# Two macaron transformer stages: routed feed-forward layers around attention, sixteen sequences

A Trainium2 kernel in raw Bass, and a series of changes to it. Each change is traced through the code, then its result is given.

The kernel runs six phases, with a feed-forward phase on each side of an attention phase, and each phase goes over 16 tiles of 512 tokens. In `attention1` every head takes one step: PE computes scores once in `pass1` for the row maximum and again, shifted, in `pass2`, the Activation engine exponentiates into a two-slot `prob`, and the Vector and Pool engines form the low parts that `values` multiplies. `pass1` runs `AHEAD` = 5 heads in front through PSUM banks 0 and 1, `pass2` uses banks 2 to 5, the outputs use bank 6, and bank 7 (`MISC`) serves all small products in turn. Each engine works through its own queue, and semaphores that count up over tiles, groups, heads and blocks order the engines against each other.

## The inputs

The reference program's inputs, by name, type and shape:

~~~text
L0_attn_x: float32 [16, 512, 128]
L0_attn_qkv_w: float32 [128, 128]
L0_attn_temp: float32 [16, 1]
L0_attn_out_w: float32 [128, 128]
L0_attn_out_b: float32 [128]
L0_ffn_W1: float32 [4, 128, 512]
L0_ffn_b1: float32 [4, 512]
L0_ffn_W2: float32 [4, 512, 128]
L0_ffn_b2: float32 [4, 128]
L0_ffn_Wg: float32 [128, 4]
L0_ffn_bg: float32 [4]
L1_attn_w_qkv: float32 [128, 384]
L1_attn_w_proj: float32 [128, 128]
L1_attn_b_proj: float32 [128]
L1_ffn_expert_sel: float32 [32, 128]
L1_ffn_keys: float32 [32, 128, 64]
L1_ffn_values: float32 [32, 64, 128]
~~~

## The kernel

This version passes the check below. Parts that the changes do not touch are left out, as marked.

~~~python
from contextlib import ExitStack
import numpy as np
import concourse.bass as bass
from concourse import mybir
ALU = mybir.AluOpType
ACT = mybir.ActivationFunctionType
AXX = mybir.AxisListType.X
F32 = mybir.dt.float32
F32R = mybir.dt.float32r
BF16 = mybir.dt.bfloat16
FP16 = mybir.dt.float16
P = 128
D = 128
BATCH, SEQ = 16, 512
BLK = SEQ // P
TILES = BATCH
PAIRS = TILES // 2
HEADS, HD = 16, 8
E0, FF0 = 4, 512
FB0 = FF0 // P
E1, FF1 = 32, 64
FB1 = E1 * FF1 // P
PER1 = P // FF1
TOP1 = 4
LEAD = 3
BIG = 3.0e38
LN_EPS = 1e-5
GROUPS, HPG = 4, 4
VC = 3 * HD + 1
SCALE = HD ** -0.5
POOL_FB = (2, 5, 8, 11, 14)
POOL_KB = 2
AHEAD = 5
EARLY = 3
FIRST = (0, 0, TILES, 0, 0, TILES)
KIND = (0, 1, 0, 3, 4, 3)
HP = 2
# ... lines 38 to 84 left out
def macaron(nc, x_in, w, const, out):
    whole = ExitStack()
    with whole:
        def sem(name):
            return whole.enter_context(nc.semaphore(name))
        def persistent(name, shape, dt=F32):
            return whole.enter_context(nc.sbuf_tensor(name, shape, dt))
        ps = whole.enter_context(nc.psum_tensor("ps", [P, 8, 512], F32))
# ... lines 93 to 109 left out
        def early_sb(name, shape, dt=F32):
            return early.enter_context(nc.sbuf_tensor(name, shape, dt))
# ... lines 112 to 132 left out
        with ExitStack() as once_own:
            bias_f = once_own.enter_context(nc.sbuf_tensor("bias_f", [P, 2, 512], F32))
            bias_p = once_own.enter_context(nc.sbuf_tensor("bias_p", [P, 3, 2, 512], BF16))
            bias_r = once_own.enter_context(nc.sbuf_tensor("bias_r", [P, 2, 2, 512], F32))
        ffn0_own = ExitStack()
        def ffn0_sb(name, shape, dt=F32):
            return ffn0_own.enter_context(nc.sbuf_tensor(name, shape, dt))
# ... lines 140 to 145 left out
        def att0_sb(name, shape, dt=F32):
            return att0_own.enter_context(nc.sbuf_tensor(name, shape, dt))
# ... lines 148 to 164 left out
        def ffn1_memory():
            with ExitStack() as own:
                def sb(name, shape, dt=F32):
                    return own.enter_context(nc.sbuf_tensor(name, shape, dt))
# ... lines 169 to 180 left out
        def late_sb(name, shape, dt=F32):
            return late.enter_context(nc.sbuf_tensor(name, shape, dt))
# ... lines 183 to 197 left out
        with ExitStack() as once_own:
            stage_l = [once_own.enter_context(nc.sbuf_tensor(f"stage_l{b}", [P, 2048], F32)) for b in range(2)]
# ... lines 200 to 214 left out
        def sig(ph, name):
            ph = KIND[ph]
            if (ph, name) not in signals:
                signals[ph, name] = sem(f"{name}_{ph}")
            return signals[ph, name]
        class Chain:
            def __init__(self, eng, s, per_tile):
                self.eng, self.s, self.per, self.n, self.t = eng, s, per_tile, 0, 0
            def tile(self, t):
                assert self.n in (0, self.per), (self.n, self.per, self.s)
                self.t, self.n = t, 0
            def step(self, ins):
                self.n += 1
                return ins.then_inc(self.s, 1)
            def settle(self):
                self.eng.wait_ge(self.s, self.t * self.per + self.n)
            def settle_alone(self):
                pass_wait(self.eng, self.s, self.t * self.per + self.n)
        passed = {}
        def pass_wait(eng, s, value):
            if eng not in passed:
                passed[eng] = sem(f"passed{len(passed)}")
            eng.wait_ge(s, value)
            eng.sem_inc(passed[eng], 1)
# ... lines 239 to 246 left out
        def barrier(eng, n):
            eng.drain().then_inc(phase_end, 1)
            eng.wait_ge(phase_end, 4 * n)
        FFN0_PH, FFN1_PH = (0, 2), (3, 5)
        TR, SM = 0, 1
# ... lines 252 to 254 left out
        WT, SC, PT, PR, YA = 1, 2, 3, 4, 5
        PASS1, PASS2, OB, MISC = 0, 2, 6, 7
        def prob_hi(s):
            return prob[:, s].bitcast(BF16).rearrange("p b (n two) -> p b n two", two=2)[:, :, :, 1]
        def wide(bank, rows=P, dt=F32):
            v = ps[0:rows, bank, :]
            return v if dt == F32 else v.bitcast(dt)
        def rows4(bank):
            return ps[:, bank, :].rearrange("p (b n) -> p b n", b=BLK)
# ... lines 264 to 308 left out
        def _(pool):
# ... lines 310 to 315 left out
            def rstd_of(ph):
                def head(t, p):
                    ve = sig(ph, "var_eps")
                    pass_wait(pool, sig(ph, "meanvar"), t + 1)
                    pool.tensor_scalar(var_eps[:], meanvar[:, :, 1], LN_EPS, None, ALU.add).then_inc(ve, 1)
                    pool.wait_ge(ve, t + 1)
                    pool.tensor_tensor(rstd[:], var_eps[:], neg_half[:], ALU.pow).then_inc(sig(ph, "rstd"), 1)
# ... lines 323 to 342 left out
            for ph in (3, 4, 5):
# ... lines 344 to 349 left out
                else:
# ... lines 351 to 355 left out
                    def value_part(t, p, i):
# ... lines 357 to 359 left out
                        if i == 0:
                            vc.tile(t)
                            pass_wait(pool, sig(4, "v32"), t + 1)
                        part, cur = i // 2, [src, rest[0], rest[1]][i // 2]
                        for b in range(BLK):
# ... lines 365 to 373 left out
                    def step4(t, p, h, more):
                        n, q = t + 1, 1 - p
                        if h == 3 and more:
                            rstd_of(4)(n, q)
                        pool.wait_ge(sig(4, "prob"), t * 2 * HEADS + 2 * h + 2)
                        s, kb = h % HP, slice(BLK - POOL_KB, BLK)
                        pool.tensor_tensor(prob_lo[:, s, kb], prob[:, s, kb], prob_hi(s)[:, kb],
# ... lines 381 to 398 left out
        def _(act):
            def copy(o, i):
                return act.activation(o, i, ACT.Copy)
            def transposed(ph, t, p):
                act.wait_ge(sig(ph, "tr"), t + 1)
                copy(xnT[:], wide(TR)).then_inc(sig(ph, "xnT"), 1)
                copy(xnT_hl[p][:, 0, :], wide(TR)).then_inc(sig(ph, "x_hi"), 1)
            def ffn0(ph):
                def hot(t, p):
                    act.wait_ge(sig(ph, "hotT"), t + 1)
                    src = wide(SM, dt=BF16)[0:3 * E0, 512:1024]
                    copy(onehotT[p][0:3 * E0, :], src).then_inc(sig(ph, "onehotT"), 1)
                def head(t, p):
                    transposed(ph, t, p)
                    if ph == 0:
                        act.wait_ge(setup, 2)
                    hot(t, p)
# ... lines 416 to 428 left out
                def sigmoid(t, p):
                    act.wait_ge(sig(ph, "logit"), t + 1)
                    act.activation(m["sig"][:], m["logit"][:], ACT.Sigmoid).then_inc(sig(ph, "sigm"), 1)
                def gateT(t, p):
                    act.wait_ge(sig(ph, "gT"), t + 1)
                    copy(m["gateT"][p][0:3 * E1, :], wide(TR, dt=BF16)[0:3 * E1, 0:512])\
                        .then_inc(sig(ph, "gateT"), 1)
                def head(t, p):
                    transposed(ph, t, p)
                    sigmoid(t, p)
                    act.wait_ge(sig(ph, "zeroed"), 1 + FIRST[ph] // TILES)
                    gateT(t, p)
                def high(t, fb):
                    act.wait_ge(sig(ph, "m"), t * FB1 + fb + 1)
                    copy(m["hi"][:, fb % 4, :], m["m32"][:, fb % 4, :]).then_inc(sig(ph, "hi"), 1)
# ... lines 444 to 469 left out
                def second(t, p):
                    act.wait_ge(sig(ph, "piT"), t + 1)
                    copy(piT[:], wide(PT)).then_inc(sig(ph, "piT_sb"), 1)
                    act.wait_ge(sig(ph, "pi_rows"), t + 1)
                    act.activation(pi_rows[:], wide(PR), ACT.Copy, accum_out=pi_sum[:])\
                       .then_inc(sig(ph, "pi_sum"), 1)
                def body(t, p, more):
                    second(t, p)
                    if more:
                        head(t + 1, 1 - p)
                over_tiles(act, ph, head, body)
            def attention1():
                ph = 4
                one_row = small[:, 10:11]
                def queries(t, g, dst, name):
                    act.wait_ge(sig(ph, name), t * GROUPS + g + 1)
                    copy(dst, wide(MISC)).then_inc(sig(ph, name + "_sb"), 1)
                def key_pads(t, g):
                    act.wait_ge(sig(ph, "ks"), t * GROUPS + g + 1)
                    for j in range(HPG):
                        r = slice(32 * j, 32 * j + 32)
# ... lines 491 to 493 left out
                def head_a(t, p):
                    act.wait_ge(sig(ph, "tr"), t + 1)
                    copy(xnT[:], wide(MISC)).then_inc(sig(ph, "xnT"), 1)
                    copy(xnT_hl[p][:, 0, :], wide(MISC)).then_inc(sig(ph, "x_hi"), 1)
                def head_b(t, p):
                    act.wait_ge(sig(ph, "v"), t + 1)
                    copy(v32[:], rows4(MISC)).then_inc(sig(ph, "v32"), 1)
                def exps(t, h):
                    s = h % HP
                    for half in range(2):
                        act.wait_ge(sig(ph, "st"), t * 2 * HEADS + 2 * h + half + 1)
                        b0 = PASS2 + 2 * half
                        act.activation(prob[:, s, 2 * half:2 * half + 2, :], ps[:, b0:b0 + 2, :], ACT.Exp,
                                       scale=SCALE).then_inc(sig(ph, "prob"), 1)
                def project(t):
                    act.wait_ge(sig(ph, "oT"), t + 1)
                    copy(oT[:], wide(MISC)).then_inc(sig(ph, "oT_sb"), 1)
                def step(t, p, h, more, before=None):
                    n, q = t + 1, 1 - p
                    exps(t, h)
                    if h == 0:
                        key_pads(t, 2)
                    if h == 1:
                        queries(t, 2, q_st[:, 0, :], "qs")
                        if before is not None:
                            project(before)
                    if h == 3:
                        queries(t, 1, q_sh[:, 1, :], "qsh")
                    if h == 4:
                        key_pads(t, 3)
                        if more:
                            head_a(n, q)
                    if h == 5:
                        queries(t, 3, q_st[:, 1, :], "qs")
                        if more:
                            head_b(n, q)
                    if h == 7:
                        queries(t, 2, q_sh[:, 0, :], "qsh")
                    if h == 9 and more:
                        key_pads(n, 0)
                    if h == 10 and more:
                        queries(n, 0, q_st[:, 0, :], "qs")
                    if h == 11:
                        queries(t, 3, q_sh[:, 1, :], "qsh")
                    if h == 12 and more:
                        key_pads(n, 1)
                    if h == 13 and more:
                        queries(n, 1, q_st[:, 1, :], "qs")
                    if h == 15 and more:
                        queries(n, 0, q_sh[:, 0, :], "qsh")
# ... lines 544 to 554 left out
                def body(t, p, more):
                    for h in range(EARLY, HEADS):
                        step(t, p, h, more)
                    if more:
                        for h in range(EARLY):
                            step(t + 1, 1 - p, h, True, before=t)
                    else:
                        project(t)
# ... lines 563 to 576 left out
        def _(dve):
            def copy(o, i):
                return dve.tensor_copy(o, i)
            def sub(o, a, b):
                return dve.tensor_tensor(o, a, b, ALU.subtract)
# ... lines 582 to 592 left out
            def flat(ap):
                dims = "abcd"[:len(ap.shape) - 1]
                return ap if len(ap.shape) == 2 else ap.rearrange(f"p {' '.join(dims)} -> p ({' '.join(dims)})")
            def x_block(ph, t, b):
                return x[:, bass.ds((t - FIRST[ph]) * BLK + b, 1), :]
            def x_tile(ph, t):
                return x[:, bass.ds((t - FIRST[ph]) * BLK, BLK), :]
            def normalise(ph, t, part):
                if part == 0:
                    if ph > 0:
                        dve.wait_ge(sig(ph - 1, "x_done"), (t - FIRST[ph] + FIRST[ph - 1]) * 4 + 4)
                    for b in range(BLK):
                        last = dve.bn_stats(stats[:, b, :], x_block(ph, t, b))
                    last.then_inc(sig(ph, "stats"), 1)
                    pass_wait(dve, sig(ph, "stats"), t + 1)
                    for b in range(BLK):
                        last = dve.bn_aggr(meanvar[:, b, :], stats[:, b, :])
                    last.then_inc(sig(ph, "meanvar"), 1)
                else:
                    dve.wait_ge(sig(ph, "rstd"), t + 1)
                    for b in range(BLK):
                        last = dve.tensor_scalar(xn[:, b, :], x_block(ph, t, b),
                                                 meanvar[:, b, 0:1], rstd[:, b:b + 1],
                                                 ALU.subtract, ALU.mult)
                    last.then_inc(sig(ph, "xn"), 1)
            def x_low(ph, t, p):
                dve.wait_ge(sig(ph, "x_hi"), t + 1)
                sub(xnT_hl[p][:, 1, :], xnT[:], xnT_hl[p][:, 0, :].bitcast(F32)).then_inc(sig(ph, "x_lo"), 1)
            dve.wait_ge(consts, 16 * 16)
# ... lines 622 to 630 left out
            for k in range(2):
                once.step(dve.tensor_scalar(bias_r[:, 0, k], bias_p[:, 0, k], small[:, 3 * k:3 * k + 1], None,
                                            ALU.mult))
                once.settle()
# ... lines 635 to 638 left out
                once.step(dve.scalar_tensor_tensor(out=bias_m[:, k], in0=bias_p[:, 2, k],
                                                   scalar=small[:, 3 * k + 2:3 * k + 3],
                                                   in1=bias_r[:, 1, k], op0=ALU.mult, op1=ALU.add))
            once.step(dve.tensor_scalar(ones3[:], ones3[:], small[:, 11:12], None, ALU.add))
            once.step(dve.tensor_tensor(temp_ind[:], temp_b[:], small[:, 16:16 + HEADS], ALU.mult))
            unstage(0, (flat(sel_expert[:]),))
# ... lines 645 to 652 left out
            def ffn0(ph):
                rc = Chain(dve, sig(ph, "route_steps"), 8)
                ac = Chain(dve, sig(ph, "add_steps"), BLK * E0)
                def route(t, p):
                    rc.tile(t)
# ... lines 658 to 669 left out
                    rc.settle()
                    rc.step(dve.tensor_reduce(first[:], equal[:], AXX, ALU.max))
                    rc.settle()
                    rc.step(dve.tensor_tensor(logit[:], equal[:], first[:].unsqueeze(2).broadcast_to(bc),
                                              ALU.is_equal))
                    rc.settle()
                    rc.step(dve.tensor_scalar(half_hot[p][:], logit[:], 0.5, None, ALU.mult))
                    for k in range(3):
                        last = copy(onehot[:, :, E0 * k:E0 * k + E0], logit[:])
# ... lines 679 to 681 left out
                def masked(t, p, e):
                    dve.wait_ge(sig(ph, "mask"), t * E0 + e + 1)
                    dve.tensor_tensor(x_masked[p][:, e], xnT_hl[p][:].bitcast(F32),
                                      wide(MASK + e % 2).unsqueeze(1).broadcast_to([P, 2, SEQ]),
                                      ALU.mult).then_inc(sig(ph, "x_masked"), 1)
                def g_low(t, fb):
                    dve.wait_ge(sig(ph, "g_hi"), t * FB0 + fb + 1)
                    sub(g_lo[:, fb], g32[:, fb], g_hi[:, fb].bitcast(F32)).then_inc(sig(ph, "g_lo"), 1)
# ... lines 690 to 709 left out
                def body(t, p, more):
                    n, q = t + 1, 1 - p
                    ac.tile(t)
# ... lines 713 to 731 left out
            def ffn1(ph):
                m = ffn1_mem
                rc = Chain(dve, sig(ph, "route_steps"), 11)
                def top(t, p):
                    rc.tile(t)
# ... lines 737 to 765 left out
                def low(t, fb):
                    if fb not in POOL_FB:
                        dve.wait_ge(sig(ph, "hi"), t * FB1 + fb + 1)
                        sub(m["lo"][:, fb % 4], m["m32"][:, fb % 4], m["hi"][:, fb % 4].bitcast(F32))\
                            .then_inc(sig(ph, "lo_dve"), 1)
                def head(t, p):
                    normalise(ph, t, 0)
                    normalise(ph, t, 1)
                    x_low(ph, t, p)
                    top(t, p)
# ... lines 776 to 796 left out
            def attention0():
# ... lines 798 to 800 left out
                def head(t, p):
# ... lines 802 to 804 left out
                    hc.tile(t)
                    dve.wait_ge(sig(ph, "wsq"), t + 1)
                    hc.step(dve.tensor_scalar(inv2[:], norm2[:], 1e-24, None, ALU.max))
                    hc.settle()
                    hc.step(dve.reciprocal(inv2[:], inv2[:]))
                    hc.settle()
                    hc.step(dve.tensor_scalar(norm_ind[:], temp_ind[:], inv2[:], None, ALU.mult))
                    hc.settle()
                    dve.sem_inc(sig(ph, "norm_ind"), 1)
# ... lines 814 to 829 left out
                def body(t, p, more):
                    bc_.tile(t)
                    dve.wait_ge(sig(ph, "pi_sum"), t + 1)
                    bc_.step(dve.tensor_tensor_reduce(out=prod[:], in0=wsq[p][:], in1=pi_rows[:], scale=1.0,
                                                      scalar=0.0, op0=ALU.mult, op1=ALU.add,
                                                      accum_out=dots[:, 0:1]))
                    bc_.step(dve.tensor_scalar(dots[:, 1:2], pi_sum[:], 1e-8, None, ALU.add))
                    bc_.settle()
                    bc_.step(dve.reciprocal(dots[:, 2:3], dots[:, 1:2]))
# ... lines 839 to 843 left out
                    bc_.settle()
                    bc_.step(dve.tensor_scalar(dots[:, 1:2], dots[:, 0:1], -1.0, None, ALU.mult))
                    bc_.settle()
                    dve.scalar_tensor_tensor(out=outT[:], in0=w32[p][:], scalar=dots[:, 1:2], in1=pi_rows[:],
# ... lines 848 to 858 left out
            def attention1():
                ph = 4
                rp = Chain(dve, sig(ph, "rope_steps"), 6)
                oc = Chain(dve, sig(ph, "o_steps"), 3 * GROUPS)
                xc = Chain(dve, sig(ph, "x_steps"), 2)
                def rotary(t, p, i):
                    if i == 0:
                        rp.tile(t)
                    dve.wait_ge(sig(ph, "qk"), t * 4 + i + 1)
                    dve.tensor_tensor(rope[:, i % 2], wide(MISC), (cos_t, sin_t)[i % 2][:],
                                      ALU.mult).then_inc(sig(ph, "qk_read"), 1)
                    if i % 2:
                        dve.wait_ge(sig(ph, "qk_read"), t * 4 + i + 1)
                        rp.step(dve.tensor_tensor(rope[:, 2], rope[:, 0], rope[:, 1], ALU.add))
                        rp.settle()
                        rp.step(copy(qk_hl[p][:, i // 2, 0], rope[:, 2]))
                        rp.settle()
                        rp.step(sub(qk_hl[p][:, i // 2, 1], rope[:, 2], qk_hl[p][:, i // 2, 0].bitcast(F32)))
                        rp.settle()
                        dve.sem_inc(sig(ph, "qk_hl"), 1)
                def maxima(t, g, j, blocks=range(BLK)):
                    for b in blocks:
                        dve.wait_ge(sig(ph, "s1"), (t * GROUPS + g) * 16 + 4 * j + b + 1)
                        dve.tensor_reduce(qmax[:, g % 2, j, b:b + 1], wide(PASS1 + b % 2), AXX,
                                          ALU.max).then_inc(sig(ph, "qmax"), 1)
                def minus_max(t, g):
                    dve.wait_ge(sig(ph, "qmax"), (t * GROUPS + g + 1) * 16)
                    to = shift[:, g % 2].rearrange("p b (j r) -> p b j r", r=32)[:, :, :, 3 * HD]
                    dve.tensor_scalar(to, qmax[:, g % 2].rearrange("p j b -> p b j"), -1.0, None,
                                      ALU.mult).then_inc(sig(ph, "shift"), 1)
                def low(t, h):
                    dve.wait_ge(sig(ph, "prob"), t * 2 * HEADS + 2 * h + 1)
                    s, kb = h % HP, slice(0, BLK - POOL_KB)
                    sub(prob_lo[:, s, kb], prob[:, s, kb], prob_hi(s)[:, kb]).then_inc(sig(ph, "lo_dve"), 1)
                def output(t, g):
                    if g == 0:
                        oc.tile(t)
                    dve.wait_ge(sig(ph, "pv"), (t * GROUPS + g + 1) * HPG)
                    o = ps[:, OB, 0:HPG * BLK * VC].rearrange("p (n c) -> p n c", c=VC)
                    oc.step(dve.tensor_reduce(o_sum[:], o[:, :, 0:3 * HD].rearrange("p n (k d) -> p n d k", k=3),
                                              AXX, ALU.add))
                    oc.step(dve.reciprocal(o_rcp[:], o[:, :, 3 * HD]))
                    oc.settle()
                    dve.sem_inc(sig(ph, "o_read"), 1)
                    to = o_all[:].rearrange("p b (h d) -> p h b d", d=HD)[:, HPG * g:HPG * g + HPG]
                    src = o_sum[:].rearrange("p (j b) d -> p j b d", j=HPG)
                    rcp = o_rcp[:].rearrange("p (j b) -> p j b", j=HPG)
                    for j in range(HPG):
                        last = dve.tensor_tensor(to[:, j], src[:, j],
                                                 rcp[:, j].unsqueeze(2).broadcast_to([P, BLK, HD]), ALU.mult)
                    oc.step(last)
                    oc.settle()
                    if g == GROUPS - 1:
                        dve.sem_inc(sig(ph, "o_all"), 1)
                def head(t, p):
# ... lines 914 to 916 left out
                    for i in range(4):
                        rotary(t, p, i)
                    for h in range(AHEAD):
                        maxima(t, h // HPG, h % HPG)
                        if h == HPG - 1:
                            minus_max(t, 0)
                    for h in range(EARLY):
                        step(t, p, h, True)
                def add_projected(t):
                    xc.tile(t)
                    dve.wait_ge(sig(ph, "y"), t + 1)
                    xc.step(dve.tensor_tensor(x_tile(ph, t), x_tile(ph, t), rows4(MISC), ALU.add))
                    xc.settle()
                    xc.step(dve.tensor_tensor(x_tile(ph, t), x_tile(ph, t),
                                              out_b1[:].unsqueeze(1).broadcast_to([P, BLK, D]), ALU.add))
                    xc.settle()
                    dve.sem_inc(sig(ph, "x_done"), 4)
                def step(t, p, h, more, before=None):
                    n, q = t + 1, 1 - p
                    if h == 3 and more:
                        normalise(ph, n, 0)
                    if h == 4 and more:
                        normalise(ph, n, 1)
                    ahead = h + AHEAD
                    if ahead < HEADS or more:
                        maxima(t + ahead // HEADS, ahead % HEADS // HPG, ahead % HPG, (0, 1))
                    if h >= 1:
                        low(t, h - 1)
                    elif before is not None:
                        low(before, HEADS - 1)
                    if h == 6 and more:
                        rotary(n, q, 0)
                    if h == 8 and more:
                        rotary(n, q, 3)
                    if ahead < HEADS or more:
                        maxima(t + ahead // HEADS, ahead % HEADS // HPG, ahead % HPG, (2, 3))
                    if h % HPG == 0 and h > 0:
                        output(t, h // HPG - 1)
                    if h == 0 and before is not None:
                        output(before, GROUPS - 1)
                    if h == 2 and before is not None:
                        add_projected(before)
                    if ahead % HPG == HPG - 1 and (ahead < HEADS or more):
                        minus_max(t + ahead // HEADS, ahead % HEADS // HPG)
                    if h == 5 and more:
                        x_low(ph, n, q)
                    if h == 6 and more:
                        rotary(n, q, 1)
                    if h == 7 and more:
                        rotary(n, q, 2)
                def body(t, p, more):
                    for h in range(EARLY, HEADS):
                        step(t, p, h, more)
                    if more:
                        for h in range(EARLY):
                            step(t + 1, 1 - p, h, True, before=t)
                    else:
                        low(t, HEADS - 1)
                        output(t, GROUPS - 1)
                        add_projected(t)
                over_tiles(dve, ph, head, body)
# ... lines 978 to 1004 left out
        def _(pe):
            def three(dst, w_hi, w_lo, x_hi, x_lo, start=True, stop=True):
                pe.matmul(dst, w_hi, x_hi, start=start, stop=False)
                pe.matmul(dst, w_hi, x_lo, start=False, stop=False)
                return pe.matmul(dst, w_lo, x_hi, start=False, stop=stop)
            def transpose_in(ph, t, bank):
                pe.wait_ge(sig(ph, "xn"), t + 1)
                for b in range(BLK):
                    last = pe.transpose(rows4(bank)[:, b], xn[:, b], ident[:])
                last.then_inc(sig(ph, "tr"), 1)
            def route(ph, t, weights, n):
                pe.wait_ge(sig(ph, "xnT"), t + 1)
                for b in range(BLK):
                    dst = ps[:, SM, b * E0:b * E0 + E0] if n == E0 else rows4(SM)[:, b, 0:n]
                    last = pe.matmul(dst, xnT[:, b * P:b * P + P], weights, start=True, stop=True)
                last.then_inc(sig(ph, "lg"), 1)
            def ffn0(ph):
                def hotT(t):
                    pe.wait_ge(sig(ph, "hot"), t + 1)
                    dst = wide(SM, dt=BF16)[0:3 * E0, 512:1024]
                    for b in range(BLK):
                        last = pe.transpose(dst[:, b * P:b * P + P], onehot[:, b], ident_b[:])
                    last.then_inc(sig(ph, "hotT"), 1)
# ... lines 1028 to 1034 left out
                def up(t, p, fb):
                    dst = wide(H0 + fb % 2)
                    if fb >= 2:
                        pe.wait_ge(sig(ph, "gelu"), t * FB0 + fb - 1)
                    pe.matmul(dst, bias_m[:, 0, fb * P:fb * P + P], onehotT[p][:], start=True, stop=False)
                    for e in range(E0):
                        if fb == 0:
                            pe.wait_ge(sig(ph, "x_masked"), t * E0 + e + 1)
                        c = slice(fb * P, fb * P + P)
                        last = three(dst, w1_hl[:, 0, e, c], w1_hl[:, 1, e, c], x_masked[p][:, e, 0],
                                     x_masked[p][:, e, 1], start=False, stop=(e == E0 - 1))
                    last.then_inc(sig(ph, "h"), 1)
                def down(t, tb):
# ... lines 1048 to 1050 left out
                    if tb == 0:
                        pe.wait_ge(sig(ph, "g_lo"), t * FB0 + 1)
                    pe.matmul(dst, ones3[:], bias_m[:, 1], start=True, stop=False)
                    c = slice(tb * P, tb * P + P)
                    for fb in range(FB0):
                        if tb == 0 and fb > 0:
                            pe.wait_ge(sig(ph, "g_lo"), t * FB0 + fb + 1)
                        pe.matmul(dst, g_hi[:, fb, c], w2_hl[:, 0, fb], start=False, stop=False)
                        pe.matmul(dst, g_hi[:, fb, c], w2_hl[:, 1, fb], start=False, stop=False)
                        last = pe.matmul(dst, g_lo[:, fb, c], w2_hl[:, 0, fb], start=False,
                                         stop=(fb == FB0 - 1))
                    last.then_inc(sig(ph, "y"), 1)
# ... lines 1063 to 1086 left out
            def ffn1(ph):
# ... lines 1088 to 1115 left out
                def start(t, p):
                    pe.wait_ge(sig(ph, "x_lo"), t + 1)
                    pe.wait_ge(sig(ph, "gateT"), t + 1)
                def head(t, p):
                    transpose_in(ph, t, TR)
                    route(ph, t, router1[:], E1)
                    gateT(t, p)
                    start(t, p)
                def body(t, p, more):
                    n, q = t + 1, 1 - p
                    if not (isinstance(t, int) and t == FIRST[ph]):
                        start(t, p)
                    for fb in range(FB1 + LEAD):
# ... lines 1129 to 1173 left out
            def attention1():
                ph = 4
                def queries(t, g, p, name):
                    s = stack_sel[:, g]
                    pe.matmul(wide(MISC), s[:, 0], qk_hl[p][:, 0, 0], start=True, stop=False)
                    last = pe.matmul(wide(MISC), s[:, 1], qk_hl[p][:, 0, 1], start=False, stop=True)
                    if name == "qsh":
                        for b in range(BLK):
                            last = pe.matmul(rows4(MISC)[:, b], shift[:, g % 2, b], ident_r[:], start=False,
                                             stop=True, skip_group_check=True)
                    last.then_inc(sig(ph, name), 1)
                def keys(t, g, p):
                    s = stack_sel[:, g]
                    pe.matmul(wide(MISC), s[:, 2], qk_hl[p][:, 1, 0], start=True, stop=False)
                    pe.matmul(wide(MISC), s[:, 3], qk_hl[p][:, 1, 1], start=False, stop=True)\
                      .then_inc(sig(ph, "ks"), 1)
                def pass1(t, g, j, blocks=range(BLK)):
                    if j == 0 and 0 in blocks:
                        pe.wait_ge(sig(ph, "qs_sb"), t * GROUPS + g + 1)
                    for b in blocks:
                        if not (isinstance(t, int) and t == g == 0 and 4 * j + b < 2):
                            pe.wait_ge(sig(ph, "qmax"), (t * GROUPS + g) * 16 + 4 * j + b - 1)
                        pe.matmul(wide(PASS1 + b % 2), q_st[:, g % 2, b * P:b * P + P], k_pad[:, HPG * g + j],
                                  start=True, stop=True).then_inc(sig(ph, "s1"), 1)
                def pass2(t, h, half, first=False):
                    if h % HPG == 0 and half == 0:
                        pe.wait_ge(sig(ph, "qsh_sb"), t * GROUPS + h // HPG + 1)
                    for b in (2 * half, 2 * half + 1):
                        if b % 2 == 0 and not first:
                            pe.wait_ge(sig(ph, "prob"), t * 2 * HEADS + 2 * h - 1 + b // 2)
                        last = pe.matmul(wide(PASS2 + b), k_pad[:, h, b * P:b * P + P],
                                         q_sh[:, (h // HPG) % 2], start=True, stop=True)
                        if b % 2:
                            last.then_inc(sig(ph, "st"), 1)
                def values(t, h, p):
                    pe.wait_ge(sig(ph, "lo_pool"), t * HEADS + h + 1)
                    pe.wait_ge(sig(ph, "lo_dve"), t * HEADS + h + 1)
                    g, s = h // HPG, h % HP
                    if h % HPG == 0 and g > 0:
                        pe.wait_ge(sig(ph, "o_read"), t * GROUPS + g)
                    if h == 0:
                        pe.wait_ge(sig(ph, "v_parts"), t + 1)
                    hi = prob_hi(s)
                    for qb in range(BLK):
                        o0 = ((h % HPG) * BLK + qb) * VC
                        dst = ps[:, OB, o0:o0 + VC]
                        c = slice(qb * P, qb * P + P)
                        for kb in range(BLK):
                            v = v_parts[p][:, kb, h]
                            pe.matmul(dst, hi[:, kb, c], v, start=(kb == 0), stop=False)
                            last = pe.matmul(dst, prob_lo[:, s, kb, c], v, start=False, stop=(kb == BLK - 1))
                    last.then_inc(sig(ph, "pv"), 1)
                def head_v(t, p):
                    pe.wait_ge(sig(ph, "x_hi"), t + 1)
                    for b in range(BLK):
                        last = pe.matmul(rows4(MISC)[:, b], xnT[:, b * P:b * P + P], w_v[:], start=True,
                                         stop=True)
                    last.then_inc(sig(ph, "v"), 1)
                def head_qk(t, p, i):
                    if i == 0:
                        pe.wait_ge(sig(ph, "x_lo"), t + 1)
                    three(wide(MISC), w_qk[:, i, 0], w_qk[:, i, 1], xnT_hl[p][:, 0], xnT_hl[p][:, 1])\
                        .then_inc(sig(ph, "qk"), 1)
                def bank_read(name, count):
                    pe.wait_ge(sig(ph, name), count)
                def attended(t):
                    pe.wait_ge(sig(ph, "o_all"), t + 1)
                    for b in range(BLK):
                        last = pe.transpose(rows4(MISC)[:, b], o_all[:, b], ident[:])
                    last.then_inc(sig(ph, "oT"), 1)
# ... lines 1244 to 1249 left out
                def shifted(t, g, p):
                    pe.wait_ge(sig(ph, "shift"), t * GROUPS + g + 1)
                    queries(t, g, p, "qsh")
                def small_work(t, p, h, more, before):
                    n, q, g4 = t + 1, 1 - p, t * GROUPS
                    if h == 0:
                        bank_read("qsh_sb", g4 + 1)
                        keys(t, 2, p)
                    if h == 1:
                        bank_read("k_pad", g4 + 3)
                        queries(t, 2, p, "qs")
                    if h == 3:
                        bank_read("qs_sb", g4 + 3)
                        shifted(t, 1, p)
                    if h == 4:
                        bank_read("qsh_sb", g4 + 2)
                        keys(t, 3, p)
                    if h == 5:
                        if more:
                            bank_read("x_hi", n + 1)
                        else:
                            bank_read("k_pad", g4 + 4)
                        queries(t, 3, p, "qs")
                    if h == 6 and more:
                        bank_read("v32", n + 1)
                        head_qk(n, q, 0)
                    if h == 7:
                        if more:
                            bank_read("qk_read", n * 4 + 2)
                        else:
                            bank_read("qs_sb", g4 + 4)
                        shifted(t, 2, p)
                    if h == 8 and more:
                        bank_read("qk_read", n * 4 + 3)
                        head_qk(n, q, 3)
                    if h == 9 and more:
                        pe.wait_ge(sig(ph, "qk_hl"), 2 * n + 2)
                        keys(n, 0, q)
                    if h == 10 and more:
                        bank_read("k_pad", n * GROUPS + 1)
                        queries(n, 0, q, "qs")
                    if h == 11:
                        if more:
                            bank_read("qs_sb", n * GROUPS + 1)
                        else:
                            bank_read("qsh_sb", g4 + 3)
                        shifted(t, 3, p)
                    if h == 12 and more:
                        bank_read("qsh_sb", g4 + 4)
                        keys(n, 1, q)
                    if h == 13 and more:
                        bank_read("k_pad", n * GROUPS + 2)
                        queries(n, 1, q, "qs")
                    if h == 15 and more:
                        bank_read("qs_sb", n * GROUPS + 2)
                        shifted(n, 0, q)
                def late_work(t, p, h, more, before):
                    n, q, g4 = t + 1, 1 - p, t * GROUPS
                    if h == 1 and before is not None:
                        bank_read("qs_sb", g4 + 3)
                        attended(before)
                    if h == 2 and before is not None:
                        project(before)
                    if h == 4 and more:
                        bank_read("k_pad", g4 + 4)
                        transpose_in(ph, n, MISC)
                    if h == 5 and more:
                        bank_read("qs_sb", g4 + 4)
                        head_v(n, q)
                    if h == 6 and more:
                        bank_read("qk_read", n * 4 + 1)
                        head_qk(n, q, 1)
                    if h == 7 and more:
                        bank_read("qsh_sb", g4 + 3)
                        head_qk(n, q, 2)
                def step(t, p, h, more, before=None):
                    first = h == 0 and before is None
                    ahead = h + AHEAD
                    scores = ahead < HEADS or more
                    t1, g, j = t + ahead // HEADS, ahead % HEADS // HPG, ahead % HPG
                    if scores:
                        pass1(t1, g, j, (0, 1))
                    pass2(t, h, 0, first)
                    small_work(t, p, h, more, before)
                    if scores:
                        pass1(t1, g, j, (2,))
                    pass2(t, h, 1, first)
                    if scores:
                        pass1(t1, g, j, (3,))
                    if h > 0:
                        values(t, h - 1, p)
                    elif before is not None:
                        values(before, HEADS - 1, 1 - p)
                    late_work(t, p, h, more, before)
                def head(t, p):
                    pe.wait_ge(sig(ph, "weights"), 1)
                    transpose_in(ph, t, MISC)
                    head_v(t, p)
                    bank_read("v32", t + 1)
                    head_qk(t, p, 0)
                    for i in range(1, 4):
                        bank_read("qk_read", t * 4 + i)
                        head_qk(t, p, i)
                    pe.wait_ge(sig(ph, "qk_hl"), 2 * t + 2)
                    for g in range(2):
                        if g == 1:
                            bank_read("qs_sb", t * GROUPS + 1)
                        keys(t, g, p)
                        bank_read("k_pad", t * GROUPS + g + 1)
                        queries(t, g, p, "qs")
                    bank_read("qs_sb", t * GROUPS + 2)
                    for h in range(AHEAD):
                        if h == HPG:
                            shifted(t, 0, p)
                        pass1(t, h // HPG, h % HPG)
                    pe.wait_ge(sig(ph, "qsh_sb"), t * GROUPS + 1)
                    for h in range(EARLY):
                        step(t, p, h, True)
                def body(t, p, more):
                    for h in range(EARLY, HEADS):
                        step(t, p, h, more)
                    if more:
                        for h in range(EARLY):
                            step(t + 1, 1 - p, h, True, before=t)
                    else:
                        values(t, HEADS - 1, p)
# ... lines 1376 to 1392 left out
def kernel(**inputs):
    import concourse.bacc as _bacc
    from concourse.bass_utils import run_bass_kernel_spmd as _run
    def a(name):
        return np.asarray(inputs[name])
# ... lines 1398 to 1413 left out
    data.update({f"c_{k}": v for k, v in token_constants().items()})
    nc = _bacc.Bacc("TRN2", target_bir_lowering=False, num_devices=1)
    arrays, d = {}, {}
    for name, v in data.items():
        v = np.ascontiguousarray(v)
        arrays[f"in_{name}"] = v
        d[name] = nc.dram_tensor(f"in_{name}", v.shape, mybir.dt.from_np(v.dtype), kind="ExternalInput").ap()
    out = nc.dram_tensor("out_0", (BATCH, SEQ, D), F32, kind="ExternalOutput").ap()
    const = {k[2:]: v for k, v in d.items() if k.startswith("c_")}
    weights = dict(
# ... lines 1424 to 1433 left out
        ],
        staged_late=[(const["stack"], GROUPS * 4 * P), (d["w_qk"], 4 * P)],
    )
    macaron(nc, d["x"], weights, const, out)
# ... lines 1438 to 1440 left out
~~~

## The check

Each version is built for the chip and then run in the instruction-level simulator with its race detector on. The run must end, and the outputs must be finite and agree with the reference within bounds. A version can fail by a data race (a PSUM bank conflict among them), a semaphore race, a deadlock, NaN or inf, wrong values, a read of memory that it has not written, or a refusal by the build. The simulator fills memory that was never written with NaN and refuses most reads of bytes that still belong to an earlier tile.

## Change 1, to the kernel above

~~~diff
--- before.py
+++ after.py
@@ -887,7 +887,7 @@
                     dve.tensor_scalar(to, qmax[:, g % 2].rearrange("p j b -> p b j"), -1.0, None,
                                       ALU.mult).then_inc(sig(ph, "shift"), 1)
                 def low(t, h):
-                    dve.wait_ge(sig(ph, "prob"), t * 2 * HEADS + 2 * h + 1)
+                    dve.wait_ge(sig(ph, "prob"), t * 2 * HEADS + 2 * h + 2)
                     s, kb = h % HP, slice(0, BLK - POOL_KB)
                     sub(prob_lo[:, s, kb], prob[:, s, kb], prob_hi(s)[:, kb]).then_inc(sig(ph, "lo_dve"), 1)
                 def output(t, g):
~~~

The wait on `prob` in the Vector engine's `low` is raised by one, so the subtraction for head h starts after both halves of that head's `prob` are signalled. Two things are to be checked: whether the second `prob` increment of each head is reached without work that follows `low` in the Vector queue, and whether `values` still gets each `lo_dve` count before the slot of `prob` is rewritten.

`exps` adds two to `prob` per head, so the second half of head h brings it to `t * 2 * HEADS + 2 * h + 2`. That half waits for the `st` of `pass2(t, h, 1, first)` in PE step h, while `low` of head h stands in Vector step h + 1. Ahead of that `pass2`, block 2 of `pass1` needs a `qmax` from Vector step h. `shifted` in PE steps 3, 7, 11 and 15 needs `minus_max` of Vector steps 2, 6, 10 and 14, and the `rotary` counts of PE steps 7, 8 and 9 come from Vector steps 6, 7 and 8. The `xn`, `x_lo`, `o_read`, `o_all` and `lo_dve` counts that PE awaits up to there likewise come from Vector steps up to h. All of this precedes `low`, so the higher count is always reached.

`low` still adds one `lo_dve` per head, and `values(t, h, p)` waits for `t * HEADS + h + 1` in PE step h + 1. Head h + 2 reuses slot `h % HP`; its `exps` waits for `pass2` of PE step h + 2, queued behind those `values`. The Trainium skill's TensorE page states that matmuls complete in program order, so both reads of the slot are over before it is rewritten.

Verdict: it passes the check.

Result: the version passed the check.

## Change 2, to the kernel above

~~~diff
--- before.py
+++ after.py
@@ -1266,24 +1266,21 @@
                         keys(t, 3, p)
                     if h == 5:
                         if more:
-                            bank_read("x_hi", n + 1)
+                            bank_read("v32", n + 1)
                         else:
                             bank_read("k_pad", g4 + 4)
                         queries(t, 3, p, "qs")
                     if h == 6 and more:
-                        bank_read("v32", n + 1)
-                        head_qk(n, q, 0)
+                        bank_read("qk_read", n * 4 + 1)
+                        head_qk(n, q, 1)
                     if h == 7:
                         if more:
-                            bank_read("qk_read", n * 4 + 2)
+                            bank_read("qk_read", n * 4 + 3)
                         else:
                             bank_read("qs_sb", g4 + 4)
                         shifted(t, 2, p)
-                    if h == 8 and more:
-                        bank_read("qk_read", n * 4 + 3)
-                        head_qk(n, q, 3)
                     if h == 9 and more:
-                        pe.wait_ge(sig(ph, "qk_hl"), 2 * n + 2)
+                        bank_read("qk_read", n * 4 + 4)
                         keys(n, 0, q)
                     if h == 10 and more:
                         bank_read("k_pad", n * GROUPS + 1)
~~~

In `small_work`, the waits at steps 5, 6, 7 and 9 are changed, step 6 issues `head_qk(n, q, 1)` instead of `head_qk(n, q, 0)`, and step 8's `head_qk(n, q, 3)` is removed. Two things are to be checked: whether each awaited `v32` and `qk_read` count comes from matmuls issued earlier, and whether each tile's four `head_qk` products are issued once before `keys` reads `qk_hl`.

`v32` is raised by `head_b`, which the Activation engine runs in step 5 after `exps(t, 5)`. `head_b` waits for `v`, which `head_v(n, q)` gives, and PE issues that in `late_work` of step 5. The new `bank_read("v32", n + 1)` stands in `small_work` of the same step, ahead of both `pass2(t, h, 1, first)` and `late_work`.

The circle closes there. `pass2(t, 5, 0)` has brought `st` to 32t + 11, so the first half of `exps(t, 5)` runs; the second half waits for 32t + 12. That increment is the last matmul of `pass2(t, 5, 1)`, queued behind PE's wait. `head_b` is queued behind that `exps`, so `v32` stays at t + 1 while PE wants t + 2.

At the second place, `small_work` and `late_work` now issue products 1, 1 and 2 for tile n. That is three `qk` increments where `rotary(n, q, 3)` wants four, and step 6 awaits `qk_read` 4n + 1 before the first of them. These faults lie in steps 6 to 9, behind the wait of step 5 that already stops PE.

Verdict: it deadlocks.

Result: the version deadlocked.

~~~text
DeadlockException: Deadlock detected!
simulate(): machine quiescent with 14 timeline(s) still parked — deadlock:
  Core 0: PE waits for ACT, ACT waits for PE.
  The program has branches, so an instruction said to be still to come may never run.
  Core 0: PE is stuck at I-9562 (Matmult, kernel.py:1178): v32_4 (Sem129) is 1 and must be >= 2. ACT I-1572 (Activation, kernel.py:401) would add 1, but comes 2 instructions after I-1568, where ACT is stuck; 2 more instructions would add to it.
  Core 0: ACT is stuck at I-1568 (Activation, kernel.py:506): st_4 (Sem175) is 11 and must be >= 12. PE I-9412 (Matmult, kernel.py:1204) adds 1 on each pass of its loop, and PE i
~~~

## Change 3, on top of change 1

~~~diff
--- before.py
+++ after.py
@@ -876,8 +876,8 @@
                         rp.step(sub(qk_hl[p][:, i // 2, 1], rope[:, 2], qk_hl[p][:, i // 2, 0].bitcast(F32)))
                         rp.settle()
                         dve.sem_inc(sig(ph, "qk_hl"), 1)
-                def maxima(t, g, j, blocks=range(BLK)):
-                    for b in blocks:
+                def maxima(t, g, j):
+                    for b in range(BLK):
                         dve.wait_ge(sig(ph, "s1"), (t * GROUPS + g) * 16 + 4 * j + b + 1)
                         dve.tensor_reduce(qmax[:, g % 2, j, b:b + 1], wide(PASS1 + b % 2), AXX,
                                           ALU.max).then_inc(sig(ph, "qmax"), 1)
@@ -937,9 +937,6 @@
                         normalise(ph, n, 0)
                     if h == 4 and more:
                         normalise(ph, n, 1)
-                    ahead = h + AHEAD
-                    if ahead < HEADS or more:
-                        maxima(t + ahead // HEADS, ahead % HEADS // HPG, ahead % HPG, (0, 1))
                     if h >= 1:
                         low(t, h - 1)
                     elif before is not None:
@@ -948,8 +945,9 @@
                         rotary(n, q, 0)
                     if h == 8 and more:
                         rotary(n, q, 3)
+                    ahead = h + AHEAD
                     if ahead < HEADS or more:
-                        maxima(t + ahead // HEADS, ahead % HEADS // HPG, ahead % HPG, (2, 3))
+                        maxima(t + ahead // HEADS, ahead % HEADS // HPG, ahead % HPG)
                     if h % HPG == 0 and h > 0:
                         output(t, h // HPG - 1)
                     if h == 0 and before is not None:
@@ -1187,18 +1185,16 @@
                     pe.matmul(wide(MISC), s[:, 2], qk_hl[p][:, 1, 0], start=True, stop=False)
                     pe.matmul(wide(MISC), s[:, 3], qk_hl[p][:, 1, 1], start=False, stop=True)\
                       .then_inc(sig(ph, "ks"), 1)
-                def pass1(t, g, j, blocks=range(BLK)):
-                    if j == 0 and 0 in blocks:
-                        pe.wait_ge(sig(ph, "qs_sb"), t * GROUPS + g + 1)
-                    for b in blocks:
-                        if not (isinstance(t, int) and t == g == 0 and 4 * j + b < 2):
+                def pass1(t, g, j):
+                    for b in range(BLK):
+                        if 4 * j + b >= 2:
                             pe.wait_ge(sig(ph, "qmax"), (t * GROUPS + g) * 16 + 4 * j + b - 1)
                         pe.matmul(wide(PASS1 + b % 2), q_st[:, g % 2, b * P:b * P + P], k_pad[:, HPG * g + j],
                                   start=True, stop=True).then_inc(sig(ph, "s1"), 1)
-                def pass2(t, h, half, first=False):
-                    if h % HPG == 0 and half == 0:
+                def pass2(t, h, first=False):
+                    if h % HPG == 0:
                         pe.wait_ge(sig(ph, "qsh_sb"), t * GROUPS + h // HPG + 1)
-                    for b in (2 * half, 2 * half + 1):
+                    for b in range(BLK):
                         if b % 2 == 0 and not first:
                             pe.wait_ge(sig(ph, "prob"), t * 2 * HEADS + 2 * h - 1 + b // 2)
                         last = pe.matmul(wide(PASS2 + b), k_pad[:, h, b * P:b * P + P],
@@ -1323,19 +1319,14 @@
                         bank_read("qsh_sb", g4 + 3)
                         head_qk(n, q, 2)
                 def step(t, p, h, more, before=None):
-                    first = h == 0 and before is None
+                    pass2(t, h, first=(h == 0 and before is None))
+                    small_work(t, p, h, more, before)
                     ahead = h + AHEAD
-                    scores = ahead < HEADS or more
-                    t1, g, j = t + ahead // HEADS, ahead % HEADS // HPG, ahead % HPG
-                    if scores:
-                        pass1(t1, g, j, (0, 1))
-                    pass2(t, h, 0, first)
-                    small_work(t, p, h, more, before)
-                    if scores:
-                        pass1(t1, g, j, (2,))
-                    pass2(t, h, 1, first)
-                    if scores:
-                        pass1(t1, g, j, (3,))
+                    if ahead < HEADS:
+                        pass1(t, ahead // HPG, ahead % HPG)
+                    elif more:
+                        ahead -= HEADS
+                        pass1(t + 1, ahead // HPG, ahead % HPG)
                     if h > 0:
                         values(t, h - 1, p)
                     elif before is not None:
~~~

Each step's split `pass1`, `pass2` and `maxima` calls become whole calls, with `pass1` after `small_work`, and `pass1` drops its `qs_sb` wait and each group's first two `qmax` waits. Two things are to be checked: whether the previous group's `maxima` have read both `PASS1` banks before a group overwrites them, and whether `q_st` is written before each group's first `pass1`.

A group's first `pass1` runs where h + `AHEAD` is a multiple of 4: steps 3, 7, 11 and 15, for groups (t, 2), (t, 3), (n, 0) and (n, 1). In the same steps `small_work`, now in front of `pass1`, calls `shifted` for (t, 1), (t, 2), (t, 3) and (n, 0). `shifted` waits for `shift`, which `minus_max` gives only after `qmax` shows `(t * GROUPS + g + 1) * 16`, all sixteen reads of the previous group. In `head`, `shifted(t, 0, p)` likewise precedes `pass1` of group 1. Every other block waits for `(t * GROUPS + g) * 16 + 4 * j + b - 1`, the read of the block two back in its bank. The `minus_max` calls stand in Vector steps 2, 6, 10 and 14, so they wait for nothing PE issues later.

`queries` on the Activation engine writes `q_st` and raises `qs_sb`. PE awaits `g4 + 3` in step 3 and `g4 + 4` in `late_work` of step 5, or in step 7 without `more`. It awaits `n * GROUPS + 1` in step 11, `n * GROUPS + 2` in step 15, and `t * GROUPS + 2` in `head`. Each wait precedes its group's first `pass1`.

Verdict: it passes the check.

Result: the version passed the check.

## Change 4, on top of change 3

~~~diff
--- before.py
+++ after.py
@@ -887,7 +887,7 @@
                     dve.tensor_scalar(to, qmax[:, g % 2].rearrange("p j b -> p b j"), -1.0, None,
                                       ALU.mult).then_inc(sig(ph, "shift"), 1)
                 def low(t, h):
-                    dve.wait_ge(sig(ph, "prob"), t * 2 * HEADS + 2 * h + 2)
+                    dve.wait_ge(sig(ph, "prob"), t * 2 * HEADS + 2 * h + 1)
                     s, kb = h % HP, slice(0, BLK - POOL_KB)
                     sub(prob_lo[:, s, kb], prob[:, s, kb], prob_hi(s)[:, kb]).then_inc(sig(ph, "lo_dve"), 1)
                 def output(t, g):
~~~

The wait on `prob` in the Vector engine's `low` is lowered by one, so the subtraction starts after the first half of the head's `prob` is signalled. Two things are to be checked: whether the first `prob` increment covers every block that `low` reads, and whether `values` of the head two earlier has finished reading the same slot of `prob_lo` when that increment arrives.

`low` reads `prob[:, s, kb]` with `kb = slice(0, BLK - POOL_KB)`, which is blocks 0 and 1, and `prob_hi(s)[:, kb]` is a view of the same two blocks. `exps` with `half` 0 writes `prob[:, s, 0:2, :]` and carries the increment to `t * 2 * HEADS + 2 * h + 1`. The awaited count therefore covers all that `low` reads. The second half, which may still be running, writes blocks 2 and 3 only.

`values(t, h - 2, p)` reads the same slot of `prob_lo`, and PE issues it in step h - 1. That first `prob` increment waits for the `st` of `pass2` block 1 in PE step h, queued behind those `values`. The Trainium skill's TensorE page says matmuls start and complete in program order, so this `st` shows that the reads are over. Across a tile edge, `values` of head 14 stands in step 15, ahead of `pass2` of the next head 0, and `values` of head 15 stands in step 0, ahead of head 1. The subtraction thus overwrites only a slot already read.

Verdict: it passes the check.

Result: the version passed the check.

## Change 5, on top of change 3

~~~diff
--- before.py
+++ after.py
@@ -1185,9 +1185,11 @@
                     pe.matmul(wide(MISC), s[:, 2], qk_hl[p][:, 1, 0], start=True, stop=False)
                     pe.matmul(wide(MISC), s[:, 3], qk_hl[p][:, 1, 1], start=False, stop=True)\
                       .then_inc(sig(ph, "ks"), 1)
-                def pass1(t, g, j):
-                    for b in range(BLK):
-                        if 4 * j + b >= 2:
+                def pass1(t, g, j, blocks=range(BLK)):
+                    if j == 0 and 0 in blocks:
+                        pe.wait_ge(sig(ph, "qs_sb"), t * GROUPS + g + 1)
+                    for b in blocks:
+                        if not (isinstance(t, int) and t == g == 0 and 4 * j + b < 2):
                             pe.wait_ge(sig(ph, "qmax"), (t * GROUPS + g) * 16 + 4 * j + b - 1)
                         pe.matmul(wide(PASS1 + b % 2), q_st[:, g % 2, b * P:b * P + P], k_pad[:, HPG * g + j],
                                   start=True, stop=True).then_inc(sig(ph, "s1"), 1)
~~~

`pass1` gains a `blocks` parameter, a `qs_sb` wait at each group's first head, and `qmax` waits on the first two blocks of every group except the first group of tile zero. Two things are to be checked: whether each `qs_sb` count is reached without work queued behind that `pass1`, and whether each added `qmax` count is reached by `maxima` of blocks already issued.

The calls pass no `blocks`, so `0 in blocks` is true and the new `qs_sb` wait applies at each group's j = 0: steps 3, 7, 11 and 15, and twice in `head`. For groups (t, 2), (t, 3), (n, 0) and (n, 1) the counted `queries` run in Activation steps 1, 5, 10 and 13. They copy products that `small_work` issues in the PE steps of the same numbers. `head` awaits `t * GROUPS + 2` in front of its `pass1` loop, which covers both of its groups. Every count thus follows from products that PE issues before the wait.

For blocks 0 and 1 of a group the new `qmax` counts are 16(4t + g) - 1 and 16(4t + g), so they concern only earlier groups' maxima. The last four of those follow the `pass1` of steps 2, 6, 10 or 14, or of head 3 in `head`, all issued earlier. `shifted`, just ahead of each such `pass1`, already awaits a `shift` that follows all sixteen. For tile zero's first group the condition skips the wait, so no added wait can hold PE for ever.

Verdict: it passes the check.

Result: the version passed the check.
